# Expert output projection moved from plain fp32 to split fp32r products, with its weights staged and split during the cross-attention phase and SBUF buffers rearranged to fit

A Trainium2 kernel in raw Bass, reviewed for correctness before it was run.

## The reference

~~~python
import numpy as np
import jax
import jax.numpy as jnp
def _softmax(x, axis=-1):
    return jax.nn.softmax(x, axis=axis)
def _gelu(x):
    return jax.nn.gelu(x, approximate=True)
def _silu(x):
    return jax.nn.silu(x)
def _sigmoid(x):
    return jax.nn.sigmoid(x)
def _layernorm(x, axis=-1, eps=1e-05):
    m = jnp.mean(x, axis=axis, keepdims=True)
    v = jnp.var(x, axis=axis, keepdims=True)
    return (x - m) / jnp.sqrt(v + eps)
def _scatter_add(tgt, idx, src, axis=0):
    return tgt.at[idx].add(src)
def _segment_sum(src, seg, n):
    return jax.ops.segment_sum(src, seg, n)
kernel_name = 'mk_decoder_preln_d1_seqx_r8_de60f3'
def setup_inputs(seed: int=0):
    np.random.seed(seed)
    _w = jnp.asarray
    def _rec_inputs():
        import jax
        import jax.numpy as jnp
        _rk = jax.random.key(seed)
        x = 7.22e-05 + 1 * jax.random.normal(jax.random.fold_in(_rk, 1), (8, 128, 256), jnp.float32)
        _lenS = 128 - jax.random.randint(jax.random.fold_in(_rk, 7), (8,), 0, max(1, 128 // 4) + 1, jnp.int32)
        _lenS2 = 128 - jax.random.randint(jax.random.fold_in(_rk, 8), (8,), 0, max(1, 128 // 4) + 1, jnp.int32)
        _ctx_512P = jax.random.normal(jax.random.fold_in(_rk, 11), (8, 16, 64), jnp.float32)
        _ctx_512c = jax.random.dirichlet(jax.random.fold_in(_rk, 511), 0.3 * jnp.ones((16,), jnp.float32), (8, 128))
        _ctx_512t = jnp.einsum('bsk,bkd->bsd', _ctx_512c, _ctx_512P)
        _ctx_512t = _ctx_512t * jax.lax.rsqrt(jnp.mean(jnp.square(_ctx_512t)) + 1e-12) * 0.953939
        ctx_512 = -0.000514642 + 1.00011 * (_ctx_512t + 0.3 * jax.random.normal(jax.random.fold_in(_rk, 611), (8, 128, 64), jnp.float32))
        return (x, ctx_512)
    x, ctx_512 = _rec_inputs()
    def _L0_attn_setup():
        import jax, jax.numpy as jnp
        import numpy as np
        B, S, D = (2, 512, 256)
        H, DK, DV = (16, 128, 128)
        SEG = 64
        UPDATE = 'delta'
        CAUSAL = True
        key = jax.random.key(seed)
        ks = jax.random.split(key, 6)
        s = 0.02
        return {'x': jax.random.normal(ks[0], (B, S, D), jnp.float32), 'Wq': jax.random.normal(ks[1], (D, H * DK), jnp.float32) * s, 'Wk': jax.random.normal(ks[2], (D, H * DK), jnp.float32) * s, 'Wv': jax.random.normal(ks[3], (D, H * DV), jnp.float32) * s, 'Wo': jax.random.normal(ks[4], (H * DV, D), jnp.float32) * s, 'betas': jax.random.normal(ks[5], (1, H, 1, DV), jnp.float32)}
    _L0_attn_all = _L0_attn_setup()
    _L0_attn_in = {k: v for k, v in _L0_attn_all.items() if k in ('Wq', 'Wk', 'Wv', 'Wo', 'betas')}
    del _L0_attn_all
    def _L0_xattn_setup():
        import jax, jax.numpy as jnp
        import numpy as np
        B, S, H, NH, L = (2, 256, 256, 16, 64)
        HD = H // NH
        key = jax.random.key(seed)
        k1, k2, k3, k4, k5 = jax.random.split(key, 5)
        scale = 0.02
        return {'q': jax.random.normal(k1, (B, S, H), dtype=jnp.float32), 'latent_kv': jax.random.normal(k2, (B, S, L), dtype=jnp.float32), 'Wq': jax.random.normal(k3, (H, H), dtype=jnp.float32) * scale, 'Wkv_expand': jax.random.normal(k4, (2 * H, L), dtype=jnp.float32) * scale, 'Wout': jax.random.normal(k5, (H, H), dtype=jnp.float32) * scale}
    _L0_xattn_all = _L0_xattn_setup()
    _L0_xattn_in = {k: v for k, v in _L0_xattn_all.items() if k in ('Wq', 'Wkv_expand', 'Wout')}
    del _L0_xattn_all
    def _L0_ffn_setup():
        import jax, jax.numpy as jnp
        import numpy as np
        NUM_EXPERTS = 8
        TOP_K = 2
        EMB = 256
        MLP = 512
        B, S = (4, 128)
        key = jax.random.key(seed)
        ks = jax.random.split(key, 5)
        scale_x = 1.0
        return {'x': jax.random.normal(ks[0], (B, S, EMB), dtype=jnp.float32), 'gate_kernel': jax.random.normal(ks[1], (EMB, NUM_EXPERTS), dtype=jnp.float32) / np.sqrt(EMB), 'w0_kernel': jax.random.normal(ks[2], (NUM_EXPERTS, EMB, MLP), dtype=jnp.float32) / np.sqrt(EMB), 'w1_kernel': jax.random.normal(ks[3], (NUM_EXPERTS, EMB, MLP), dtype=jnp.float32) / np.sqrt(EMB), 'wo_kernel': jax.random.normal(ks[4], (NUM_EXPERTS, MLP, EMB), dtype=jnp.float32) / np.sqrt(MLP)}
    _L0_ffn_all = _L0_ffn_setup()
    _L0_ffn_in = {k: v for k, v in _L0_ffn_all.items() if k in ('gate_kernel', 'w0_kernel', 'w1_kernel', 'wo_kernel')}
    del _L0_ffn_all
    return {'x': x, 'ctx_512': ctx_512, 'L0_attn_Wq': _L0_attn_in['Wq'], 'L0_attn_Wk': _L0_attn_in['Wk'], 'L0_attn_Wv': _L0_attn_in['Wv'], 'L0_attn_Wo': _L0_attn_in['Wo'], 'L0_attn_betas': _L0_attn_in['betas'], 'L0_xattn_Wq': _L0_xattn_in['Wq'], 'L0_xattn_Wkv_expand': _L0_xattn_in['Wkv_expand'], 'L0_xattn_Wout': _L0_xattn_in['Wout'], 'L0_ffn_gate_kernel': _L0_ffn_in['gate_kernel'], 'L0_ffn_w0_kernel': _L0_ffn_in['w0_kernel'], 'L0_ffn_w1_kernel': _L0_ffn_in['w1_kernel'], 'L0_ffn_wo_kernel': _L0_ffn_in['wo_kernel']}
def reference(x, ctx_512, L0_attn_Wq, L0_attn_Wk, L0_attn_Wv, L0_attn_Wo, L0_attn_betas, L0_xattn_Wq, L0_xattn_Wkv_expand, L0_xattn_Wout, L0_ffn_gate_kernel, L0_ffn_w0_kernel, L0_ffn_w1_kernel, L0_ffn_wo_kernel):
    import jax
    import jax.numpy as jnp
    def _L0_attn_ref(x, Wq, Wk, Wv, Wo, betas):
        import jax, jax.numpy as jnp
        import numpy as np
        B, S, D = (2, 512, 256)
        H, DK, DV = (16, 128, 128)
        SEG = 64
        UPDATE = 'delta'
        CAUSAL = True
        Bsz, seq, _ = x.shape
        nseg = seq // SEG
        q = (x @ Wq).reshape(Bsz, seq, H, DK).transpose(0, 2, 1, 3)
        k = (x @ Wk).reshape(Bsz, seq, H, DK).transpose(0, 2, 1, 3)
        v = (x @ Wv).reshape(Bsz, seq, H, DV).transpose(0, 2, 1, 3)
        qs = q.reshape(Bsz, H, nseg, SEG, DK).transpose(2, 0, 1, 3, 4)
        ks_ = k.reshape(Bsz, H, nseg, SEG, DK).transpose(2, 0, 1, 3, 4)
        vs = v.reshape(Bsz, H, nseg, SEG, DV).transpose(2, 0, 1, 3, 4)
        causal_mask = jnp.tril(jnp.ones((SEG, SEG), bool))
        scale = DK ** 0.5
        beta = jax.nn.sigmoid(betas)
        def step(carry, seg):
            mem, z = carry
            qq, kk, vv = seg
            sigma_q = jax.nn.elu(qq) + 1.0
            scores = jnp.einsum('bhsk,bhtk->bhst', qq, kk) / scale
            if CAUSAL:
                scores = jnp.where(causal_mask, scores, -jnp.inf)
            att_dot = jax.nn.softmax(scores, axis=-1) @ vv
            att_mem = sigma_q @ mem / (sigma_q @ z)
            sigma_k = jax.nn.elu(kk) + 1.0
            if UPDATE == 'linear':
                mem_new = mem + jnp.einsum('bhsk,bhsv->bhkv', sigma_k, vv)
            else:
                delta = vv - sigma_k @ mem / (sigma_k @ z)
                mem_new = mem + jnp.einsum('bhsk,bhsv->bhkv', sigma_k, delta)
            z_new = z + sigma_k.sum(axis=-2, keepdims=True).transpose(0, 1, 3, 2)
            att = beta * att_mem + (1.0 - beta) * att_dot
            out = att.reshape(Bsz, SEG, H * DV) @ Wo
            return ((mem_new, z_new), out)
        mem0 = jnp.zeros((Bsz, H, DK, DV), x.dtype)
        z0 = jnp.ones((Bsz, H, DK, 1), x.dtype) / DK
        _, outs = jax.lax.scan(step, (mem0, z0), (qs, ks_, vs))
        return outs.transpose(1, 0, 2, 3).reshape(Bsz, seq, D)
    def _L0_xattn_ref(q, latent_kv, Wq, Wkv_expand, Wout):
        import jax, jax.numpy as jnp
        import numpy as np
        B, S, H, NH, L = (2, 256, 256, 16, 64)
        HD = H // NH
        b, sq, _ = q.shape
        sk = latent_kv.shape[1]
        qp = q @ Wq.T
        kv = latent_kv @ Wkv_expand.T
        k, v = jnp.split(kv, 2, axis=-1)
        qh = qp.reshape(b, sq, NH, HD).transpose(0, 2, 1, 3)
        kh = k.reshape(b, sk, NH, HD).transpose(0, 2, 1, 3)
        vh = v.reshape(b, sk, NH, HD).transpose(0, 2, 1, 3)
        inv_sqrt_d = 1.0 / jnp.sqrt(jnp.float32(HD))
        scores = jnp.einsum('bhqd,bhkd->bhqk', qh, kh) * inv_sqrt_d
        causal = jnp.tril(jnp.ones((sq, sk), dtype=bool))
        scores = jnp.where(causal, scores, jnp.finfo(scores.dtype).min)
        attn = jax.nn.softmax(scores, axis=-1)
        out = jnp.einsum('bhqk,bhkd->bhqd', attn, vh)
        out = out.transpose(0, 2, 1, 3).reshape(b, sq, H)
        return out @ Wout.T
    def _L0_ffn_ref(x, gate_kernel, w0_kernel, w1_kernel, wo_kernel):
        import jax, jax.numpy as jnp
        import numpy as np
        NUM_EXPERTS = 8
        TOP_K = 2
        EMB = 256
        MLP = 512
        B, S = (4, 128)
        gate_logits = jnp.einsum('bsd,de->bse', x, gate_kernel)
        top_k_weights, top_k_indices = jax.lax.top_k(gate_logits, TOP_K)
        top_k_weights = jax.nn.softmax(top_k_weights.astype(jnp.float32), axis=-1).astype(x.dtype)
        one_hot = jax.nn.one_hot(top_k_indices, NUM_EXPERTS, dtype=x.dtype)
        combine = jnp.einsum('bsk,bske->bse', top_k_weights, one_hot)
        h0 = jnp.einsum('bsd,edm->bsem', x, w0_kernel)
        h1 = jnp.einsum('bsd,edm->bsem', x, w1_kernel)
        inter = jax.nn.silu(h0) * h1
        out = jnp.einsum('bse,bsem,emd->bsd', combine, inter, wo_kernel)
        return out
    x = x + _L0_attn_ref(_layernorm(x, axis=-1), L0_attn_Wq, L0_attn_Wk, L0_attn_Wv, L0_attn_Wo, L0_attn_betas)
    x = x + _L0_xattn_ref(_layernorm(x, axis=-1), ctx_512, L0_xattn_Wq, L0_xattn_Wkv_expand, L0_xattn_Wout)
    x = x + _L0_ffn_ref(_layernorm(x, axis=-1), L0_ffn_gate_kernel, L0_ffn_w0_kernel, L0_ffn_w1_kernel, L0_ffn_wo_kernel)
    return x
_drawn_inputs = setup_inputs
def setup_inputs(seed=0):
    import zlib
    import numpy as np
    out = dict(_drawn_inputs(seed))
    spreads = {}
    factors = {'L0_attn_Wq': 3.777, 'L0_attn_Wk': 3.226, 'L0_xattn_Wq': 23.211}
    for name, (base, spread) in spreads.items():
        noise = np.random.default_rng([zlib.crc32(name.encode()), seed]).standard_normal(out[name].shape)
        drawn = base * np.exp(spread * noise) if base else spread * noise
        out[name] = jnp.asarray(drawn.astype(out[name].dtype))
    for name, factor in factors.items():
        out[name] = (out[name] * factor).astype(out[name].dtype)
    return out
~~~

## The kernel before

This version passed the check below.

Parts that the change does not touch are left out, as marked.

~~~python
from contextlib import ExitStack
import concourse.bass as bass
from concourse import mybir
F32 = mybir.dt.float32
F32R = mybir.dt.float32r
BF16 = mybir.dt.bfloat16
I32 = mybir.dt.int32
U32 = mybir.dt.uint32
ALU = mybir.AluOpType
ACT = mybir.ActivationFunctionType
AX = mybir.AxisListType
P = 128
BANK = 512
B, S, D = 8, 128, 256
KD = D // P
H, DK, SEG = 16, 128, 64
L = 64
NE = 8
HB = 4
HALVES = B // HB
TOK = HB * S
TURN = 4
GH = 2
NG = H // GH
LN_EPS = 1e-5
KV_BANKS = (0, 1, 6)
MASKED = -3.0e38
ATT_SCALE = 1.0 / float(DK) ** 0.5
class Core:
    def __init__(self, nc, ctx):
        self.nc, self.ctx = nc, ctx
        self.psum = ctx.enter_context(nc.psum_tensor("psum", [P, 8 * BANK], F32))
# ... lines 33 to 48 left out
    def sb(self, name, shape, dt, ctx=None):
        return (ctx or self.ctx).enter_context(self.nc.sbuf_tensor(name, shape, dt))
    def sem(self, name):
        return self.ctx.enter_context(self.nc.semaphore(name))
# ... lines 53 to 79 left out
def attention_phase(c, x, betas_t, wqk, wv, wo, ctx_t, xwq_t, xwkv_t, xwout_t, gate_w):
# ... lines 81 to 146 left out
    with nc.Block() as block:
# ... lines 148 to 209 left out
        def _(act):
# ... lines 211 to 228 left out
            def cross_copy(part):
                for i in range(4):
# ... lines 231 to 233 left out
                    act.wait_ge(kv_done, n + 1)
                    act.activation(out, c.bank[KV_BANKS[n % 3]][:, :], ACT.Copy).then_inc(kv_copied, 1)
            def evacuate_qk(n):
                act.wait_ge(proj_done, n * 2 + 1)
                act.activation(qk[:, 0:TOK], q_ps[:, :], ACT.Copy).then_inc(qk_ready, 1)
                act.wait_ge(proj_done, n * 2 + 2)
                act.activation(qk[:, TOK + SEG:2 * TOK + SEG], k_ps[:, :], ACT.Copy).then_inc(qk_ready, 1)
                if not (isinstance(n, int) and n == 0):
                    near_weights(n - 1)
# ... lines 243 to 245 left out
                act.activation(exp_neg[:, :, :, :], relu_neg[:, :, :, :], ACT.Exp, scale=-1.0).then_inc(expneg_ready, 1)
            def evacuate_values(fill, part, slot):
                act.wait_ge(v_done, fill + 1)
                act.activation(v_sb[:, slot, 2 * part:2 * part + 2, :], v_ps, ACT.Copy).then_inc(v_ready, 1)
            def transposed_x(half):
                for k in range(KD):
                    act.wait_ge(xt_done, half * KD + k + 1)
                    act.activation(xt_hi[:, k, half * TOK:(half + 1) * TOK], c.bank[4 + k][:, :], ACT.Copy).then_inc(xt_hi_ready, 1)
            split_qk(0, 0, 0)
            split_wv(0, 0)
# ... lines 256 to 263 left out
            def gate_products(h, n):
                act.wait_ge(att_done, n + 1)
                for i in range(2):
                    out = att[:, 2 * i:2 * i + 2, :, bass.ds(h, 1), :].rearrange("p b g h s -> p (h b) g s")
                    act.activation(out, att_ps[i][:, :, 0:2, :], ACT.Copy, scale=gate[:, 1, bass.ds(h, 1)]).then_inc(att_ready, 1)
            def step(s):
                if s.at(1, 0):
# ... lines 271 to 300 left out
        def _(dve):
# ... lines 302 to 305 left out
            dve.wait_ge(gate_exped, 2)
            dve.tensor_scalar(gate_exp[:, :, :], gate_exp[:, :, :], 1.0, None, ALU.add).then_inc(gate_made, 1)
            dve.wait_ge(gate_made, 1)
            dve.reciprocal(gate[:, :, :], gate_exp[:, :, :]).then_inc(gate_made, 1)
            for b in range(B):
                if b % HB == 0:
                    dve.wait_ge(x_loaded[b // HB], 16)
                dve.bn_stats(c.stats[:, b, :], c.x_sb[:, b, :]).then_inc(ln_chain, 1)
            for b in range(B):
                dve.wait_ge(ln_chain, b + 1)
# ... lines 316 to 320 left out
            def normalise(half):
                for b in range(half * HB, (half + 1) * HB):
                    dve.tensor_scalar(c.xn[:, b, :], c.x_sb[:, b, :], c.meanvar[:, b, 0:1], c.rstd[:, b:b + 1],
                                      ALU.subtract, ALU.mult).then_inc(xn_ready, 1)
            def transposed_x(half):
                for k in range(KD):
                    dve.wait_ge(xt_hi_ready, half * KD + k + 1)
                    hi = xt_hi[:, k, half * TOK:(half + 1) * TOK]
                    dve.tensor_tensor(xt_lo[:, k, half * TOK:(half + 1) * TOK], c.bank[4 + k][:, :], hi,
                                      ALU.subtract).then_inc(xt_lo_ready, 1)
            def sigma_of(n):
                dve.wait_ge(expneg_ready, n + 1)
# ... lines 333 to 339 left out
            def step(s):
# ... lines 341 to 345 left out
                dve.tensor_tensor(shifted[:, :, :], soft_ps, row_max[:, :].unsqueeze(2).to_broadcast([P, HB, SEG]),
                                  ALU.subtract).then_inc(shifted_ready, 1)
                dve.wait_ge(lin_done, s.n + 1)
                dve.tensor_reduce(sums[SEG:P, 1, :], lin_ps[SEG:P, :, :], AX.X, ALU.add)
# ... lines 350 to 354 left out
                if not s.at(0, 0):
                    dve.wait_ge(t_done, s.n)
                for seg in range(2):
                    rows = slice(seg * SEG, (seg + 1) * SEG)
                    dve.tensor_tensor(weights[rows, :, seg, :], probs[rows, :, :],
                                      inv[rows, 0, :].unsqueeze(2).to_broadcast([SEG, HB, SEG]), ALU.mult)
                dve.tensor_tensor(weights[SEG:P, :, 0, :], lin_ps[SEG:P, :, 0:SEG],
                                  inv[SEG:P, 1, :].unsqueeze(2).to_broadcast([SEG, HB, SEG]), ALU.mult).then_inc(weights_ready, 1)
                if s.looped or s.h > 0:
                    add_memory(s.h - 1, s.n - 1)
                if s.at(1, 0):
                    for b in range(HB):
                        add_output(b)
                dve.wait_ge(t_done, s.n + 1)
                dve.tensor_copy(weights_t[SEG:P, :, 0:2, :].rearrange("p b g s -> p b (g s)"), t_ps[SEG:P, :, :]).then_inc(wt_ready, 1)
                if not s.at(HALVES - 1, H - 1):
                    sigma_of(s.n + 1)
# ... lines 372 to 378 left out
            def add_output(b):
                dve.wait_ge(out_done, b + 1)
                rows = c.x_sb[:, b, :]
                dve.tensor_tensor(rows, rows, o_ps[b % 2], ALU.add).then_inc(x_added, 1)
            def normalise_for_cross(batches, n):
                for b in batches:
# ... lines 385 to 405 left out
        def _(pe):
            def transpose_x(half):
                for k in range(KD):
# ... lines 409 to 412 left out
                    last.then_inc(xt_done, 1)
            def split_product(out, left, right, pick_l, pick_r, start=True):
                n = 0
                for k in range(KD):
# ... lines 417 to 421 left out
            def project(n, half, slot, free):
                pe.wait_ge(qk_lo_ready, n + 1)
                toks = slice(half * TOK, (half + 1) * TOK)
                for i, out in enumerate((q_ps, k_ps)):
                    if free:
                        pe.wait_ge(qk_ready, n * 2 + i - 1)
                    split_product(out[:, :], (qk_hi, qk_lo), (xt_hi, xt_lo),
                                  lambda w, k: w[:, slot, (i * KD + k) * DK:(i * KD + k + 1) * DK],
                                  lambda t, k: t[:, k, toks]).then_inc(proj_done, 1)
            def project_values(fill, half, group, part, slot):
                pe.wait_ge(wv_lo_ready, group + 1)
                if not (isinstance(fill, int) and fill == 0):
# ... lines 434 to 454 left out
            def output(half):
                pe.wait_ge(wo_loaded, 16)
                pe.wait_ge(memory_added, (half + 1) * H)
                for b in range(HB):
# ... lines 459 to 467 left out
                    last.then_inc(out_done, 1)
            def cross_products(part):
                pe.wait_ge(kv_loaded, 32)
                pe.wait_ge(v_ready, HALVES * H)
# ... lines 472 to 493 left out
            def step(s):
# ... lines 495 to 500 left out
                for b in range(HB):
                    last = pe.transpose(t_ps[:, b, :], weights[:, b, :, :].rearrange("p g t -> p (g t)"), c.ident[:, :])
                last.then_inc(t_done, 1)
                if s.follows(2):
                    if s.at(0, H - 2):
# ... lines 506 to 531 left out
NX, HD = 16, 16
CROSS_SCALE = 1.0 / float(HD) ** 0.5
CH = NX // 2
ROWG = 32
def cross_phase(c):
# ... lines 537 to 563 left out
    y_ps = c.bank[7][:, KD * S:KD * S + D]
    sem = c.sem
    consts, v_zeroed, stats_made = sem("x_consts"), sem("x_v_zeroed"), sem("x_stats_made")
    xt_done, xt_ready = sem("x_xt_done"), sem("x_xt_ready")
    q_done, q_ready, sel_ready, padded = sem("x_q_done"), sem("x_q_ready"), sem("x_sel_ready"), sem("x_padded")
    s_done, max_ready, neg_ready = sem("x_s_done"), sem("x_max_ready"), sem("x_neg_ready")
    probs_ready, t_done, t_ready = sem("x_probs_ready"), sem("x_t_done"), sem("x_t_ready")
    var3_ready, std3_ready, ln3_chain, xn3_ready = sem("e_var_ready"), sem("e_std_ready"), sem("e_ln_chain"), sem("e_xn_ready")
    xt3_done, xt3_ready, logits_done = sem("e_xt_done"), sem("e_xt_ready"), sem("e_logits_done")
    inv_spread, t_first_ready = sem("x_inv_spread"), sem("x_t_first_ready")
    pv_done, inv_ready, heads_ready = sem("x_pv_done"), sem("x_inv_ready"), sem("x_heads_ready")
    it_done, it_ready, y_done, y_added = sem("x_it_done"), sem("x_it_ready"), sem("x_y_done"), sem("x_y_added")
    def chunk_heads(ch):
        return [(r * 4 + k * 2 + odd, 2 * ch + r, k, odd) for r in range(2) for k in range(KD) for odd in range(2)]
    def batches(eng, step):
        step(0, 0)
        step(1, 1)
        with eng.Fori(2, B - 1) as b:
            step(b, None)
        step(B - 1, B - 1)
    with nc.Block() as block:
        @block.sync
        def _(sp):
            c.load_experts(sp)
        @block.gpsimd
        def _(pool):
            pool.memset(mask[:, :, :], 0.0).then_inc(consts, 1)
            pool.memset(v_pad[:, :, :], 0.0).then_inc(v_zeroed, 1)
            pool.memset(parity[:, :], 0.0).then_inc(consts, 1)
            pool.wait_ge(v_zeroed, 1)
            pool.wait_ge(consts, 2)
            pool.affine_select(out=mask[:, :, :], in_=mask[:, :, :], compare_op=ALU.is_ge, fill=MASKED, base=0,
                               pattern=[[0, 4], [-1, S]], channel_multiplier=1).then_inc(consts, 1)
            n = 3
            for odd in range(2):
                col = parity[:, odd:odd + 1]
                for start in range(HD * odd, P, 2 * HD):
                    for base, fill in ((start, 1.0), (start + HD, 0.0)):
                        if base < P:
                            pool.wait_ge(consts, n)
                            pool.affine_select(out=col, in_=col, compare_op=ALU.is_gt, fill=fill, base=base,
                                               pattern=[[0, 1]], channel_multiplier=-1).then_inc(consts, 1)
                            n += 1
            c.n_x_consts = n
            pool.wait_ge(consts, n)
        @block.scalar
        def _(act):
            for i in range(4):
                act.wait_ge(q_done, i + 1)
                act.activation(q_t[:, i // 2, (i % 2) * BANK:(i % 2 + 1) * BANK], c.bank[4 + i][:, :], ACT.Copy).then_inc(q_ready, 1)
            def step(b, static):
                for ch in range(2):
                    u = 2 * b + ch
                    act.wait_ge(neg_ready, u + 1)
                    if not static == 0:
                        act.wait_ge(t_done, u - 1)
                        act.wait_ge(inv_ready, b)
                    for place, group, k, odd in chunk_heads(ch):
# ... lines 622 to 626 left out
            def copy_weights(u, ch, first):
                act.wait_ge(t_done, u + 1)
                if not first:
                    act.wait_ge(pv_done, u - 1)
                act.activation(probs_t[:, ch, CH // 2:CH, :], t_ps[:, CH // 2:CH, :], ACT.Copy).then_inc(t_ready, 1)
            batches(act, step)
            copy_weights(2 * B - 1, 1, False)
            def std_of(some, n):
                act.wait_ge(var3_ready, n)
                act.activation(c.std[:, some], c.meanvar[:, some, 1], ACT.Sqrt, bias=c.eps[:, :]).then_inc(std3_ready, 1)
            std_of(slice(0, B - 1), 1)
            for i in range(B // 2):
                if i == 1:
                    std_of(slice(B - 1, B), 2)
                act.wait_ge(xt3_done, i + 1)
                act.activation(xn_t[:, :, 2 * i * S:2 * (i + 1) * S], xt_ps[i], ACT.Copy).then_inc(xt3_ready, 1)
        @block.vector
        def _(dve):
            def pad_values(b):
                values = v_sb[:, bass.ds(b, 1), :].rearrange("p b (g o d) -> p (b g) o d", o=2, d=HD)
                out = v_pad[:, :, :].rearrange("p (g o) n -> p g (o n)", o=2)
# ... lines 648 to 653 left out
            for i in range(4):
                dve.wait_ge(xt_done, i + 1)
                dve.tensor_copy(xn_t[:, i % 2, (i // 2) * BANK:(i // 2 + 1) * BANK], c.bank[i][:, :]).then_inc(xt_ready, 1)
            def select(b, ch):
                rows = slice(2 * ch * ROWG, 2 * (ch + 1) * ROWG)
                at = bass.ds(b * S, S)
                for odd in range(2):
                    dve.tensor_scalar(q_sel[rows, odd, :, :], q_t[rows, :, at], parity[rows, odd:odd + 1], None, ALU.mult)
                dve.tensor_copy(k_sel[rows, :, :], k_t[rows, :, at]).then_inc(sel_ready, 1)
            dve.wait_ge(q_ready, 4)
            dve.wait_ge(consts, c.n_x_consts)
            select(0, 0)
            select(0, 1)
            def step(b, static):
                for ch in range(2):
# ... lines 669 to 672 left out
                    if not (static == 0):
                        dve.wait_ge(probs_ready, u - 1)
                    dve.tensor_scalar(neg_max[:, ch, :], row_max[:, ch, :], -CROSS_SCALE, None, ALU.mult).then_inc(neg_ready, 1)
                    if ch == 0 and static != 0:
                        invert_sums(b - 1)
# ... lines 678 to 686 left out
            def copy_weights(u, ch, first):
                dve.wait_ge(t_done, u + 1)
                if not first:
                    dve.wait_ge(pv_done, u - 1)
                dve.tensor_copy(probs_t[:, ch, 0:CH // 2, :], t_ps[:, 0:CH // 2, :]).then_inc(t_first_ready, 1)
            def invert_sums(b):
                dve.wait_ge(probs_ready, 2 * b + 2)
# ... lines 694 to 698 left out
            def normalise(b):
# ... lines 700 to 702 left out
                dve.wait_ge(pv_done, 2 * b + 2)
                wait_past(dve, y_done, b)
                dve.tensor_tensor(heads_t[:, :, :], ht_ps, inv_t[:, :, :], ALU.mult).then_inc(heads_ready, 1)
            def add_output(b):
                dve.wait_ge(y_done, b + 1)
                rows = c.x_sb[:, bass.ds(b, 1), :].rearrange("p b d -> p (b d)")
                dve.tensor_tensor(rows, rows, y_ps, ALU.add).then_inc(y_added, 1)
                dve.wait_ge(y_added, b + 1)
                dve.bn_stats(c.stats[:, bass.ds(b, 1), :].rearrange("p b n -> p (b n)"), rows).then_inc(stats_made, 1)
            batches(dve, step)
            invert_sums(B - 1)
# ... lines 714 to 720 left out
            def layernorm(b):
                dve.tensor_scalar(c.xn[:, b, :], c.x_sb[:, b, :], c.meanvar[:, b, 0:1], c.rstd[:, b:b + 1],
                                  ALU.subtract, ALU.mult).then_inc(xn3_ready, 1)
            dve.wait_ge(std3_ready, 1)
            dve.reciprocal(c.rstd[:, 0:B - 1], c.std[:, 0:B - 1]).then_inc(ln3_chain, 1)
# ... lines 726 to 740 left out
        def _(pe):
# ... lines 742 to 746 left out
            for i in range(4):
                pe.wait_ge(xt_ready, 2 * (i % 2) + 2)
                for k in range(KD):
                    last = pe.matmul(c.bank[4 + i][:, :], wq[:, k, (i // 2) * P:(i // 2 + 1) * P],
                                     xn_t[:, k, (i % 2) * BANK:(i % 2 + 1) * BANK], start=k == 0, stop=k == KD - 1)
                last.then_inc(q_done, 1)
            pe.wait_ge(q_ready, 4)
            pe.wait_ge(consts, c.n_x_consts)
# ... lines 755 to 766 left out
            def weigh(b, ch):
                pe.wait_ge(t_ready, 2 * b + ch + 1)
                pe.wait_ge(t_first_ready, 2 * b + ch + 1)
                if ch == 0:
# ... lines 771 to 778 left out
            def transpose_weights(b, ch, first):
                pe.wait_ge(probs_ready, 2 * b + ch + 1)
                if not first:
                    pe.wait_ge(t_ready, 2 * b + ch)
                    pe.wait_ge(t_first_ready, 2 * b + ch)
                for place in range(CH):
                    last = pe.transpose(t_ps[:, place, :], probs[:, ch, place, :], c.ident[:, :])
                last.then_inc(t_done, 1)
            def transpose_inverse(b):
                pe.wait_ge(inv_spread, b + 1)
# ... lines 789 to 792 left out
            def project(b):
                pe.wait_ge(heads_ready, b + 1)
                for k in range(KD):
                    last = pe.matmul(y_ps, heads_t[:, k, :], wout[:, k, :], start=k == 0, stop=k == KD - 1)
                last.then_inc(y_done, 1)
            scores(0, 0, True)
            def step(b, static):
# ... lines 800 to 829 left out
                if i > 0:
                    choose(i - 1)
            choose(B // 2 - 1).then_inc(logits_done, 1)
    phase.close()
M = 512
KM = M // P
TOPK = 2
PICKS = TOPK * B
TILES = (TOPK * B * S + NE * (P - 1)) // P
EW = 2 * KD * M + KM * D
def expert_phase(c, xn_dram, picks_dram, out):
    nc = c.nc
    phase = ExitStack()
    def sb(name, shape, dt):
        return c.sb(name, shape, dt, phase)
    xn, logits = c.xn, c.logits
    iota_i = sb("e_iota_i", [P, P + 1], I32)
    iota = sb("e_iota", [P, P + 1], F32)
    tile_start = sb("e_tile_start", [P, TILES + 1], F32)
# ... lines 849 to 871 left out
    row_hot = sb("e_row_hot", [P, PICKS, P], BF16)
    pick = sb("e_pick", [P, TILES], F32)
    wrap = sb("e_wrap", [P, TILES], F32)
    spare = sb("e_spare", [P, TILES], F32)
    token_f = sb("e_token_f", [P, TILES], F32)
    token_row = sb("e_token_row", [P, TILES], U32)
    pick_row = sb("e_pick_row", [P, TILES], U32)
    ended = sb("e_ended", [1, TILES, NE], F32)
    owner_f = sb("e_owner_f", [1, TILES], F32)
    owner = sb("e_owner", [1, TILES], I32)
    x_rows = sb("e_x_rows", [P, 2, D], F32)
    x_cols = sb("e_x_cols", [P, 2, KD, P], F32)
    silu = sb("e_silu", [P, 2, M], F32)
    inner = sb("e_inner", [P, 2, M], F32)
    inner_t = sb("e_inner_t", [P, 2, KM, P], F32)
    y_rows = sb("e_y_rows", [P, 2, D], F32)
    picked = sb("e_picked", [P, TOPK, B, D], F32)
    x_ps = c.bank[0][:, 0:KD * P].rearrange("p (k t) -> p k t", k=KD)
    t_ps = c.bank[1].rearrange("p (m t) -> p m t", m=KM)
    y_ps = [c.bank[2][:, 0:D], c.bank[3][:, 0:D]]
    h_ps = [(c.bank[4], c.bank[5]), (c.bank[6], c.bank[7])]
    rank_ps = c.bank[1][:, 0:(B + 1) * NE].rearrange("p (b e) -> p b e", b=B + 1)
    invert_ps = c.bank[2][:, 0:3 * TILES].rearrange("p (q t) -> p q t", q=3)
    sem = c.sem
    consts, iota_made = sem("e_consts"), sem("e_iota_made")
    route, diff_ready, ratio_ready = sem("e_route"), sem("e_diff_ready"), sem("e_ratio_ready")
    either_ready, counts_done = sem("e_either_ready"), sem("e_counts_done")
    xn_stored, hot_ready, inverted = sem("e_xn_stored"), sem("e_hot_ready"), sem("e_inverted")
    tokens_known, picks_known, owner_known = sem("e_tokens_known"), sem("e_picks_known"), sem("e_owner_known")
    x_loaded = [sem(f"e_x_loaded{i}") for i in range(2)]
    y_stored = [sem(f"e_y_stored{i}") for i in range(2)]
    x_done, x_ready = sem("e_x_done"), sem("e_x_ready")
    h_done, silu_ready, inner_ready = sem("e_h_done"), sem("e_silu_ready"), sem("e_inner_ready")
    t_done, t_ready, y_done, y_ready = sem("e_t_done"), sem("e_t_ready"), sem("e_y_done"), sem("e_y_ready")
    gathered = [sem(f"e_gathered{i}") for i in range(B)]
    mixed, out_stored = sem("e_mixed"), sem("e_out_stored")
    def tiles(eng, step):
        for slot in range(2):
            step(slot, slot, 0, TILES - 1 - slot)
        with eng.Fori(1, (TILES - 3) // 2) as pair:
            for slot in range(2):
                step(pair * 2 + slot, slot, pair, None)
        for tile in range(TILES - 3, TILES):
            step(tile, tile % 2, tile // 2, TILES - 1 - tile)
    def more(left, n):
        return left is None or left >= n
    with nc.Block() as block:
        @block.sync
        def _(sp):
            sp.dma_start(xn_dram.rearrange("(b p) d -> p b d", p=P), xn[:, :, :]).then_inc(xn_stored, 16)
            for slot in range(2):
                sp.wait_ge(y_stored[slot], 16 * ((TILES + 1 - slot) // 2))
            picks = picks_dram[0:PICKS * P, :].rearrange("(k b p) d -> p k b d", k=TOPK, b=B)
            for b in range(B):
                sp.dma_start(picked[:, :, b, :], picks[:, :, b, :]).then_inc(gathered[b], 16)
            for b in range(B):
                sp.wait_ge(mixed, TOPK * (b - b % 2) + 3 + b % 2)
                sp.dma_start(out[b], c.x_sb[:, b, :]).then_inc(out_stored, 16)
            sp.wait_ge(out_stored, 16 * B)
        @block.gpsimd
        def _(pool):
            pool.memset(ones[:, :], 1.0).then_inc(consts, 1)
            pool.memset(before[:, :], 1.0).then_inc(consts, 1)
            pool.wait_ge(consts, 2)
# ... lines 936 to 948 left out
            def store(tile):
                slot = tile % 2
                pool.wait_ge(y_ready, tile + 1)
                pool.indirect_dma_start(out=picks_dram, out_offset=bass.IndirectOffsetOnAxis(ap=pick_row[:, tile:tile + 1], axis=0),
                                        in_=y_rows[:, slot, :], in_offset=None).then_inc(y_stored[slot], 16)
            load(0)
            load(1)
# ... lines 956 to 964 left out
        def _(act):
            act.wait_ge(diff_ready, 1)
            act.activation(ratio[:, :], diff[:, :], ACT.Exp).then_inc(ratio_ready, 1)
            def columns(tile, slot):
                act.wait_ge(x_done, tile + 1)
                act.activation(x_cols[:, slot, :, :], x_ps, ACT.Copy).then_inc(x_ready, 1)
            def silu_of(tile, slot):
                act.wait_ge(h_done, tile * 2 + 1)
                act.activation(silu[:, slot, :], h_ps[slot][0], ACT.Silu).then_inc(silu_ready, 1)
            columns(0, 0)
            columns(1, 1)
            silu_of(0, 0)
            def step(tile, slot, pair, left):
                act.wait_ge(t_done, tile + 1)
                act.activation(inner_t[:, slot, :, :], t_ps, ACT.Copy).then_inc(t_ready, 1)
                if more(left, 2):
                    columns(tile + 2, slot)
                if more(left, 1):
                    silu_of(tile + 1, 1 - slot)
            tiles(act, step)
        @block.vector
        def _(dve):
            n_route = [0]
            def chained(instruction):
# ... lines 989 to 1002 left out
            chained(last)
            dve.tensor_tensor(diff[:, :], top[:, :, 1], top[:, :, 0], ALU.subtract).then_inc(diff_ready, 1)
            chained(dve.tensor_copy(chosen_id[:, :, :], top_idx[:, :, 0:TOPK]))
            ids = iota[:, 0:NE].unsqueeze(1).to_broadcast([P, B, NE])
# ... lines 1007 to 1034 left out
            dve.tensor_tensor(in_tile[:, :, 1, :], in_tile[:, :, 2, :], iota[:, 0:PICKS].unsqueeze(2).to_broadcast([P, PICKS, TILES]),
                              ALU.mult)
            for k in range(TOPK):
                some = slice(k * B, (k + 1) * B)
                dve.tensor_tensor(row_hot[:, some, :], iota[:, 0:P].unsqueeze(1).to_broadcast([P, B, P]),
                                  at_row[:, some].unsqueeze(2).to_broadcast([P, B, P]), ALU.is_equal).then_inc(hot_ready, 1)
            chained(dve.tensor_tensor(ended[:, :, :], end_tile[0:1, :].unsqueeze(1).to_broadcast([1, TILES, NE]),
                                      iota[0:1, 0:TILES].unsqueeze(2).to_broadcast([1, TILES, NE]), ALU.is_le))
            chained(dve.tensor_reduce(owner_f[:, :], ended[:, :, :], AX.X, ALU.add))
            chained(dve.tensor_scalar(owner_f[:, :], owner_f[:, :], float(NE - 1), float(EW), ALU.min, ALU.mult))
            dve.tensor_copy(owner[:, :], owner_f[:, :]).then_inc(owner_known, 1)
            dve.wait_ge(inverted, 1)
            chained(dve.tensor_scalar(wrap[:, :], invert_ps[:, 1, :], float(B), -float(B * S), ALU.is_ge, ALU.mult))
            chained(dve.tensor_scalar(pick[:, :], invert_ps[:, 1, :], float(P), None, ALU.mult))
            chained(dve.tensor_tensor(pick[:, :], pick[:, :], invert_ps[:, 0, :], ALU.add))
            chained(dve.tensor_tensor(token_f[:, :], pick[:, :], wrap[:, :], ALU.add))
            dve.tensor_copy(token_row[:, :], token_f[:, :]).then_inc(tokens_known, 1)
            chained(dve.tensor_scalar(spare[:, :], invert_ps[:, 2, :], -1.0, 1.0, ALU.mult, ALU.add))
            chained(dve.tensor_tensor(spare[:, :], spare[:, :], spare_row[:, :], ALU.mult))
            chained(dve.tensor_tensor(spare[:, :], spare[:, :], pick[:, :], ALU.add))
            dve.tensor_copy(pick_row[:, :], spare[:, :]).then_inc(picks_known, 1)
            def gated(tile, slot):
                dve.wait_ge(h_done, tile * 2 + 2)
                dve.wait_ge(silu_ready, tile + 1)
                dve.tensor_tensor(inner[:, slot, :], h_ps[slot][1], silu[:, slot, :], ALU.mult).then_inc(inner_ready, 1)
            gated(0, 0)
            def step(tile, slot, pair, left):
                if more(left, 1):
                    gated(tile + 1, 1 - slot)
                dve.wait_ge(y_done, tile + 1)
                wait_past(dve, y_stored[slot], pair * 16)
                dve.tensor_copy(y_rows[:, slot, :], y_ps[slot]).then_inc(y_ready, 1)
            tiles(dve, step)
            for b in range(0, B, 2):
                for k in range(TOPK):
                    for i in range(2):
                        if k == 0:
                            dve.wait_ge(gathered[b + i], 16)
                        else:
                            dve.wait_ge(mixed, TOPK * b + i + 1)
                        dve.scalar_tensor_tensor(out=c.x_sb[:, b + i, :], in0=picked[:, k, b + i, :], scalar=share[:, k, b + i:b + i + 1],
                                                 in1=c.x_sb[:, b + i, :], op0=ALU.mult, op1=ALU.add).then_inc(mixed, 1)
        @block.tensor
        def _(pe):
            pe.wait_ge(consts, 3)
            pe.wait_ge(either_ready, 1)
            pe.matmul(rank_ps, before[:, :], either[:, :, :], start=True, stop=False, skip_group_check=True)
            for b in range(B):
                last = pe.matmul(rank_ps[:, b + 1:B + 1, :], ones[:, :], either[:, b:b + 1, :].to_broadcast([P, B - b, NE]),
                                 start=False, stop=b == B - 1, skip_group_check=True)
            last.then_inc(counts_done, 1)
            for n in range(PICKS):
                if n % B == 0:
                    pe.wait_ge(hot_ready, n // B + 1)
                last = pe.matmul(invert_ps, row_hot[:, n, :], in_tile[:, n, :, :], start=n == 0, stop=n == PICKS - 1)
            last.then_inc(inverted, 1)
            def expert_of(tile):
                return pe.value_load(owner[0:1, bass.ds(tile, 1)], min_val=0, max_val=(NE - 1) * EW)
            def columns(tile, slot, pair, first):
                pe.wait_ge(x_loaded[slot], pair * 16 + 16)
                if not first:
                    pe.wait_ge(x_ready, tile)
                for k in range(KD):
                    last = pe.transpose(x_ps[:, k, :], x_rows[:, slot, k * P:(k + 1) * P], c.ident[:, :])
                last.then_inc(x_done, 1)
            def expand(tile, slot, i, at):
                if i == 0:
                    pe.wait_ge(x_ready, tile + 1)
                for k in range(KD):
                    last = pe.matmul(h_ps[slot][i], x_cols[:, slot, k, :], c.expert_w[:, bass.ds(at + (i * KD + k) * M, M)],
                                     start=k == 0, stop=k == KD - 1)
                last.then_inc(h_done, 1)
            def transpose_inner(tile, slot):
                pe.wait_ge(inner_ready, tile + 1)
                wait_past(pe, t_ready, tile)
                for m in range(KM):
                    last = pe.transpose(t_ps[:, m, :], inner[:, slot, m * P:(m + 1) * P], c.ident[:, :])
                last.then_inc(t_done, 1)
            def reduce(tile, slot, pair, at):
                pe.wait_ge(t_ready, tile + 1)
                wait_past(pe, y_ready, pair * 2)
                for m in range(KM):
                    last = pe.matmul(y_ps[slot], inner_t[:, slot, m, :], c.expert_w[:, bass.ds(at + 2 * KD * M + m * D, D)],
                                     start=m == 0, stop=m == KM - 1)
                last.then_inc(y_done, 1)
            pe.wait_ge(owner_known, 1)
            pe.wait_ge(picks_known, 1)
            pe.wait_ge(c.experts_loaded, 16 * NE)
            columns(0, 0, 0, True)
            at = expert_of(0)
            for i in range(2):
                expand(0, 0, i, at)
            columns(1, 1, 0, False)
            def step(tile, slot, pair, left):
                if more(left, 1):
                    at_next = expert_of(tile + 1)
                    expand(tile + 1, 1 - slot, 0, at_next)
                transpose_inner(tile, slot)
                if more(left, 2):
                    columns(tile + 2, slot, pair + 1, False)
                if more(left, 1):
                    expand(tile + 1, 1 - slot, 1, at_next)
                reduce(tile, slot, pair, expert_of(tile))
            tiles(pe, step)
    phase.close()
def decoder_layer(nc, x, betas_t, wqk, wv, wo, ctx_t, xwq_t, xwkv_t, xwout_t, gate_w, expert_w, out):
    xn_dram = nc.dram_tensor("xn_dram", (B * S, D), F32, kind="Internal").ap()
    picks_dram = nc.dram_tensor("picks_dram", ((PICKS + TILES) * P, D), F32, kind="Internal").ap()
    with ExitStack() as ctx:
        c = Core(nc, ctx)
        c.experts_loaded = c.sem("experts_loaded")
        attention_phase(c, x, betas_t, wqk, wv, wo, ctx_t, xwq_t, xwkv_t, xwout_t, gate_w)
        c.expert_w = c.sb("expert_w", [P, NE * EW], F32)
        def load_experts(sp):
            for e in range(NE):
                sp.dma_start(c.expert_w[:, e * EW:(e + 1) * EW], expert_w[e]).then_inc(c.experts_loaded, 16)
        c.load_experts = load_experts
        cross_phase(c)
        expert_phase(c, xn_dram, picks_dram, out)
def kernel(x, ctx_512, L0_attn_Wq, L0_attn_Wk, L0_attn_Wv, L0_attn_Wo, L0_attn_betas, L0_xattn_Wq, L0_xattn_Wkv_expand,
           L0_xattn_Wout, L0_ffn_gate_kernel, L0_ffn_w0_kernel, L0_ffn_w1_kernel, L0_ffn_wo_kernel):
    import numpy as np
    import concourse.bacc as bacc
    from concourse.bass_utils import run_bass_kernel_spmd
    def laid(a):
        return np.ascontiguousarray(a)
    def rows(w):
        w = np.asarray(w)
        lead = w.shape[:-2]
# ... lines 1164 to 1168 left out
    arrays = {
        "x": laid(x),
        "betas_t": laid(np.asarray(L0_attn_betas).reshape(H, DK).T),
        "wqk": laid(np.concatenate([rows(by_head(L0_attn_Wq, 1)), rows(by_head(L0_attn_Wk, 1))], axis=-1)),
        "wv": laid(rows(by_head(L0_attn_Wv, GH)[[*range(NG), 0]])),
        "wo": laid(np.asarray(L0_attn_Wo).reshape(H, DK, D)),
        "ctx_t": laid(np.asarray(ctx_512).transpose(0, 2, 1)),
        "xwq_t": laid(np.asarray(L0_xattn_Wq).T),
        "xwkv_t": laid(np.asarray(L0_xattn_Wkv_expand).T),
        "xwout_t": laid(np.asarray(L0_xattn_Wout).T),
        "gate_w": laid(L0_ffn_gate_kernel),
        "expert_w": laid(np.concatenate([rows(L0_ffn_w0_kernel), rows(L0_ffn_w1_kernel), rows(L0_ffn_wo_kernel)], axis=-1)),
    }
    nc = bacc.Bacc("TRN2", target_bir_lowering=False, num_devices=1)
    args = [nc.dram_tensor(f"in_{name}", a.shape, mybir.dt.from_np(a.dtype), kind="ExternalInput").ap() for name, a in arrays.items()]
    out = nc.dram_tensor("out_0", (B, S, D), F32, kind="ExternalOutput").ap()
    decoder_layer(nc, *args, out)
    r = run_bass_kernel_spmd(nc, [{f"in_{name}": a for name, a in arrays.items()}], core_ids=[0])
    return r.results[0]["out_0"]
~~~

## The change

The change replaces the fp32 matmuls of the expert down-projection with three fp32r products: high×high, high×low and low×high. During cross attention, sync loads `wo` expert by expert into the idle `xn_t` buffer, and gpsimd splits each into `expert_wo_hi` and `expert_wo_lo`. In the expert phase ScalarE writes the rounded transposed activation and VectorE writes its remainder. To pay for the extra weight storage, the gathered rows reuse `c.v` and `c.k_t`, and the owner table holds one offset for each weight layout.

~~~diff
--- before.py
+++ after.py
@@ -569,8 +569,10 @@
     s_done, max_ready, neg_ready = sem("x_s_done"), sem("x_max_ready"), sem("x_neg_ready")
     probs_ready, t_done, t_ready = sem("x_probs_ready"), sem("x_t_done"), sem("x_t_ready")
     var3_ready, std3_ready, ln3_chain, xn3_ready = sem("e_var_ready"), sem("e_std_ready"), sem("e_ln_chain"), sem("e_xn_ready")
     xt3_done, xt3_ready, logits_done = sem("e_xt_done"), sem("e_xt_ready"), sem("e_logits_done")
+    wo_loaded = [sem(f"e_wo_loaded{i}") for i in range(2)]
+    wo_hi_ready, wo_split = sem("e_wo_hi_ready"), sem("e_wo_split")
     inv_spread, t_first_ready = sem("x_inv_spread"), sem("x_t_first_ready")
     pv_done, inv_ready, heads_ready = sem("x_pv_done"), sem("x_inv_ready"), sem("x_heads_ready")
     it_done, it_ready, y_done, y_added = sem("x_it_done"), sem("x_it_ready"), sem("x_y_done"), sem("x_y_added")
     def chunk_heads(ch):
@@ -584,8 +586,13 @@
     with nc.Block() as block:
         @block.sync
         def _(sp):
             c.load_experts(sp)
+            sp.wait_ge(q_done, 4)
+            for e in range(NE):
+                if e >= 2:
+                    sp.wait_ge(wo_split, e - 1)
+                sp.dma_start(xn_t[:, e % 2, :], c.expert_wo[e]).then_inc(wo_loaded[e % 2], 16)
         @block.gpsimd
         def _(pool):
             pool.memset(mask[:, :, :], 0.0).then_inc(consts, 1)
             pool.memset(v_pad[:, :, :], 0.0).then_inc(v_zeroed, 1)
@@ -605,8 +612,14 @@
                                                pattern=[[0, 1]], channel_multiplier=-1).then_inc(consts, 1)
                             n += 1
             c.n_x_consts = n
             pool.wait_ge(consts, n)
+            for e in range(NE):
+                cols = slice(e * OW, (e + 1) * OW)
+                pool.wait_ge(wo_loaded[e % 2], 16 * (e // 2 + 1))
+                pool.tensor_copy(c.expert_wo_hi[:, cols], xn_t[:, e % 2, :]).then_inc(wo_hi_ready, 1)
+                pool.wait_ge(wo_hi_ready, e + 1)
+                pool.tensor_tensor(c.expert_wo_lo[:, cols], xn_t[:, e % 2, :], c.expert_wo_hi[:, cols], ALU.subtract).then_inc(wo_split, 1)
         @block.scalar
         def _(act):
             for i in range(4):
                 act.wait_ge(q_done, i + 1)
@@ -634,8 +647,9 @@
             def std_of(some, n):
                 act.wait_ge(var3_ready, n)
                 act.activation(c.std[:, some], c.meanvar[:, some, 1], ACT.Sqrt, bias=c.eps[:, :]).then_inc(std3_ready, 1)
             std_of(slice(0, B - 1), 1)
+            act.wait_ge(wo_split, NE)
             for i in range(B // 2):
                 if i == 1:
                     std_of(slice(B - 1, B), 2)
                 act.wait_ge(xt3_done, i + 1)
@@ -835,9 +849,9 @@
 KM = M // P
 TOPK = 2
 PICKS = TOPK * B
 TILES = (TOPK * B * S + NE * (P - 1)) // P
-EW = 2 * KD * M + KM * D
+EW, OW = 2 * KD * M, KM * D
 def expert_phase(c, xn_dram, picks_dram, out):
     nc = c.nc
     phase = ExitStack()
     def sb(name, shape, dt):
@@ -877,16 +891,17 @@
     token_row = sb("e_token_row", [P, TILES], U32)
     pick_row = sb("e_pick_row", [P, TILES], U32)
     ended = sb("e_ended", [1, TILES, NE], F32)
     owner_f = sb("e_owner_f", [1, TILES], F32)
-    owner = sb("e_owner", [1, TILES], I32)
+    owner = sb("e_owner", [1, 2, TILES], I32)
     x_rows = sb("e_x_rows", [P, 2, D], F32)
     x_cols = sb("e_x_cols", [P, 2, KD, P], F32)
     silu = sb("e_silu", [P, 2, M], F32)
     inner = sb("e_inner", [P, 2, M], F32)
-    inner_t = sb("e_inner_t", [P, 2, KM, P], F32)
+    inner_hi = sb("e_inner_hi", [P, 2, KM, P], F32R)
+    inner_lo = sb("e_inner_lo", [P, 2, KM, P], F32R)
     y_rows = sb("e_y_rows", [P, 2, D], F32)
-    picked = sb("e_picked", [P, TOPK, B, D], F32)
+    picked = [c.v, c.k_t[:, :, :].rearrange("p k n -> p (k n)").rearrange("p (b d) -> p b d", b=B)]
     x_ps = c.bank[0][:, 0:KD * P].rearrange("p (k t) -> p k t", k=KD)
     t_ps = c.bank[1].rearrange("p (m t) -> p m t", m=KM)
     y_ps = [c.bank[2][:, 0:D], c.bank[3][:, 0:D]]
     h_ps = [(c.bank[4], c.bank[5]), (c.bank[6], c.bank[7])]
@@ -901,9 +916,9 @@
     x_loaded = [sem(f"e_x_loaded{i}") for i in range(2)]
     y_stored = [sem(f"e_y_stored{i}") for i in range(2)]
     x_done, x_ready = sem("e_x_done"), sem("e_x_ready")
     h_done, silu_ready, inner_ready = sem("e_h_done"), sem("e_silu_ready"), sem("e_inner_ready")
-    t_done, t_ready, y_done, y_ready = sem("e_t_done"), sem("e_t_ready"), sem("e_y_done"), sem("e_y_ready")
+    t_done, t_ready, t_lo_ready, y_done, y_ready = sem("e_t_done"), sem("e_t_ready"), sem("e_t_lo_ready"), sem("e_y_done"), sem("e_y_ready")
     gathered = [sem(f"e_gathered{i}") for i in range(B)]
     mixed, out_stored = sem("e_mixed"), sem("e_out_stored")
     def tiles(eng, step):
         for slot in range(2):
@@ -922,9 +937,10 @@
             for slot in range(2):
                 sp.wait_ge(y_stored[slot], 16 * ((TILES + 1 - slot) // 2))
             picks = picks_dram[0:PICKS * P, :].rearrange("(k b p) d -> p k b d", k=TOPK, b=B)
             for b in range(B):
-                sp.dma_start(picked[:, :, b, :], picks[:, :, b, :]).then_inc(gathered[b], 16)
+                for k in range(TOPK):
+                    sp.dma_start(picked[k][:, b, :], picks[:, k, b, :]).then_inc(gathered[b], 16)
             for b in range(B):
                 sp.wait_ge(mixed, TOPK * (b - b % 2) + 3 + b % 2)
                 sp.dma_start(out[b], c.x_sb[:, b, :]).then_inc(out_stored, 16)
             sp.wait_ge(out_stored, 16 * B)
@@ -975,9 +991,11 @@
             columns(1, 1)
             silu_of(0, 0)
             def step(tile, slot, pair, left):
                 act.wait_ge(t_done, tile + 1)
-                act.activation(inner_t[:, slot, :, :], t_ps, ACT.Copy).then_inc(t_ready, 1)
+                if left != TILES - 1:
+                    wait_past(act, y_done, tile - 1)
+                act.activation(inner_hi[:, slot, :, :], t_ps, ACT.Copy).then_inc(t_ready, 1)
                 if more(left, 2):
                     columns(tile + 2, slot)
                 if more(left, 1):
                     silu_of(tile + 1, 1 - slot)
@@ -1040,10 +1058,12 @@
                                   at_row[:, some].unsqueeze(2).to_broadcast([P, B, P]), ALU.is_equal).then_inc(hot_ready, 1)
             chained(dve.tensor_tensor(ended[:, :, :], end_tile[0:1, :].unsqueeze(1).to_broadcast([1, TILES, NE]),
                                       iota[0:1, 0:TILES].unsqueeze(2).to_broadcast([1, TILES, NE]), ALU.is_le))
             chained(dve.tensor_reduce(owner_f[:, :], ended[:, :, :], AX.X, ALU.add))
-            chained(dve.tensor_scalar(owner_f[:, :], owner_f[:, :], float(NE - 1), float(EW), ALU.min, ALU.mult))
-            dve.tensor_copy(owner[:, :], owner_f[:, :]).then_inc(owner_known, 1)
+            chained(dve.tensor_scalar(owner_f[:, :], owner_f[:, :], float(NE - 1), float(OW), ALU.min, ALU.mult))
+            dve.tensor_copy(owner[:, 1, :], owner_f[:, :])
+            chained(dve.tensor_scalar(owner_f[:, :], owner_f[:, :], float(EW // OW), None, ALU.mult))
+            dve.tensor_copy(owner[:, 0, :], owner_f[:, :]).then_inc(owner_known, 1)
             dve.wait_ge(inverted, 1)
             chained(dve.tensor_scalar(wrap[:, :], invert_ps[:, 1, :], float(B), -float(B * S), ALU.is_ge, ALU.mult))
             chained(dve.tensor_scalar(pick[:, :], invert_ps[:, 1, :], float(P), None, ALU.mult))
             chained(dve.tensor_tensor(pick[:, :], pick[:, :], invert_ps[:, 0, :], ALU.add))
@@ -1058,8 +1078,10 @@
                 dve.wait_ge(silu_ready, tile + 1)
                 dve.tensor_tensor(inner[:, slot, :], h_ps[slot][1], silu[:, slot, :], ALU.mult).then_inc(inner_ready, 1)
             gated(0, 0)
             def step(tile, slot, pair, left):
+                dve.wait_ge(t_ready, tile + 1)
+                dve.tensor_tensor(inner_lo[:, slot, :, :], t_ps, inner_hi[:, slot, :, :], ALU.subtract).then_inc(t_lo_ready, 1)
                 if more(left, 1):
                     gated(tile + 1, 1 - slot)
                 dve.wait_ge(y_done, tile + 1)
                 wait_past(dve, y_stored[slot], pair * 16)
@@ -1068,12 +1090,12 @@
             for b in range(0, B, 2):
                 for k in range(TOPK):
                     for i in range(2):
                         if k == 0:
-                            dve.wait_ge(gathered[b + i], 16)
+                            dve.wait_ge(gathered[b + i], 16 * TOPK)
                         else:
                             dve.wait_ge(mixed, TOPK * b + i + 1)
-                        dve.scalar_tensor_tensor(out=c.x_sb[:, b + i, :], in0=picked[:, k, b + i, :], scalar=share[:, k, b + i:b + i + 1],
+                        dve.scalar_tensor_tensor(out=c.x_sb[:, b + i, :], in0=picked[k][:, b + i, :], scalar=share[:, k, b + i:b + i + 1],
                                                  in1=c.x_sb[:, b + i, :], op0=ALU.mult, op1=ALU.add).then_inc(mixed, 1)
         @block.tensor
         def _(pe):
             pe.wait_ge(consts, 3)
@@ -1087,10 +1109,10 @@
                 if n % B == 0:
                     pe.wait_ge(hot_ready, n // B + 1)
                 last = pe.matmul(invert_ps, row_hot[:, n, :], in_tile[:, n, :, :], start=n == 0, stop=n == PICKS - 1)
             last.then_inc(inverted, 1)
-            def expert_of(tile):
-                return pe.value_load(owner[0:1, bass.ds(tile, 1)], min_val=0, max_val=(NE - 1) * EW)
+            def expert_of(tile, part, width):
+                return pe.value_load(owner[0:1, part, bass.ds(tile, 1)], min_val=0, max_val=(NE - 1) * width)
             def columns(tile, slot, pair, first):
                 pe.wait_ge(x_loaded[slot], pair * 16 + 16)
                 if not first:
                     pe.wait_ge(x_ready, tile)
@@ -1105,47 +1127,55 @@
                                      start=k == 0, stop=k == KD - 1)
                 last.then_inc(h_done, 1)
             def transpose_inner(tile, slot):
                 pe.wait_ge(inner_ready, tile + 1)
-                wait_past(pe, t_ready, tile)
+                wait_past(pe, t_lo_ready, tile)
                 for m in range(KM):
                     last = pe.transpose(t_ps[:, m, :], inner[:, slot, m * P:(m + 1) * P], c.ident[:, :])
                 last.then_inc(t_done, 1)
             def reduce(tile, slot, pair, at):
                 pe.wait_ge(t_ready, tile + 1)
                 wait_past(pe, y_ready, pair * 2)
                 for m in range(KM):
-                    last = pe.matmul(y_ps[slot], inner_t[:, slot, m, :], c.expert_w[:, bass.ds(at + 2 * KD * M + m * D, D)],
-                                     start=m == 0, stop=m == KM - 1)
+                    for wo in (c.expert_wo_hi, c.expert_wo_lo):
+                        pe.matmul(y_ps[slot], inner_hi[:, slot, m, :], wo[:, bass.ds(at + m * D, D)],
+                                  start=m == 0 and wo is c.expert_wo_hi, stop=False)
+                pe.wait_ge(t_lo_ready, tile + 1)
+                for m in range(KM):
+                    last = pe.matmul(y_ps[slot], inner_lo[:, slot, m, :], c.expert_wo_hi[:, bass.ds(at + m * D, D)],
+                                     start=False, stop=m == KM - 1)
                 last.then_inc(y_done, 1)
             pe.wait_ge(owner_known, 1)
             pe.wait_ge(picks_known, 1)
             pe.wait_ge(c.experts_loaded, 16 * NE)
             columns(0, 0, 0, True)
-            at = expert_of(0)
+            at = expert_of(0, 0, EW)
             for i in range(2):
                 expand(0, 0, i, at)
             columns(1, 1, 0, False)
             def step(tile, slot, pair, left):
                 if more(left, 1):
-                    at_next = expert_of(tile + 1)
+                    at_next = expert_of(tile + 1, 0, EW)
                     expand(tile + 1, 1 - slot, 0, at_next)
                 transpose_inner(tile, slot)
                 if more(left, 2):
                     columns(tile + 2, slot, pair + 1, False)
                 if more(left, 1):
                     expand(tile + 1, 1 - slot, 1, at_next)
-                reduce(tile, slot, pair, expert_of(tile))
+                reduce(tile, slot, pair, expert_of(tile, 1, OW))
             tiles(pe, step)
     phase.close()
-def decoder_layer(nc, x, betas_t, wqk, wv, wo, ctx_t, xwq_t, xwkv_t, xwout_t, gate_w, expert_w, out):
+def decoder_layer(nc, x, betas_t, wqk, wv, wo, ctx_t, xwq_t, xwkv_t, xwout_t, gate_w, expert_w, expert_wo, out):
     xn_dram = nc.dram_tensor("xn_dram", (B * S, D), F32, kind="Internal").ap()
     picks_dram = nc.dram_tensor("picks_dram", ((PICKS + TILES) * P, D), F32, kind="Internal").ap()
     with ExitStack() as ctx:
         c = Core(nc, ctx)
         c.experts_loaded = c.sem("experts_loaded")
         attention_phase(c, x, betas_t, wqk, wv, wo, ctx_t, xwq_t, xwkv_t, xwout_t, gate_w)
         c.expert_w = c.sb("expert_w", [P, NE * EW], F32)
+        c.expert_wo_hi = c.sb("expert_wo_hi", [P, NE * OW], F32R)
+        c.expert_wo_lo = c.sb("expert_wo_lo", [P, NE * OW], F32R)
+        c.expert_wo = expert_wo
         def load_experts(sp):
             for e in range(NE):
                 sp.dma_start(c.expert_w[:, e * EW:(e + 1) * EW], expert_w[e]).then_inc(c.experts_loaded, 16)
         c.load_experts = load_experts
@@ -1176,9 +1206,10 @@
         "xwq_t": laid(np.asarray(L0_xattn_Wq).T),
         "xwkv_t": laid(np.asarray(L0_xattn_Wkv_expand).T),
         "xwout_t": laid(np.asarray(L0_xattn_Wout).T),
         "gate_w": laid(L0_ffn_gate_kernel),
-        "expert_w": laid(np.concatenate([rows(L0_ffn_w0_kernel), rows(L0_ffn_w1_kernel), rows(L0_ffn_wo_kernel)], axis=-1)),
+        "expert_w": laid(np.concatenate([rows(L0_ffn_w0_kernel), rows(L0_ffn_w1_kernel)], axis=-1)),
+        "expert_wo": laid(rows(L0_ffn_wo_kernel)),
     }
     nc = bacc.Bacc("TRN2", target_bir_lowering=False, num_devices=1)
     args = [nc.dram_tensor(f"in_{name}", a.shape, mybir.dt.from_np(a.dtype), kind="ExternalInput").ap() for name, a in arrays.items()]
     out = nc.dram_tensor("out_0", (B, S, D), F32, kind="ExternalOutput").ap()
~~~

## The check

The check is the build for the chip, then a run in the instruction-level simulator with its race detector on. The run must end, and the outputs must be finite and agree with the reference within bounds. The ways it can end:

A. it passes
B. a data race: two accesses to the same memory (SBUF, PSUM or DRAM) that nothing orders, a PSUM bank conflict among them
C. a semaphore race: a wait that different increments can meet, or an increment or clear that is not ordered with a wait and can change what the wait sees
D. deadlock or hang: instructions wait on each other for ever, whether the build finds the cycle, the simulator stops, or the run times out
E. NaN or inf turns up in an output or on the way
F. wrong values: finite, but they differ from the reference by more than the check allows
G. a read of memory that was never written or still holds another tile's data, or an access out of bounds
H. the build refuses the kernel: no space, an operand or instruction that the hardware rules do not allow, or a check of the builder such as low-precision accumulation
I. the chip stops the program with an error

## The review, before the run

**Staging through `xn_t`.** The earlier readers are the four query products. `sp.wait_ge(q_done, 4)` covers them, and through `xt_ready` the VectorE writes before them.
- The slots alternate. Load `e` waits for `wo_split >= e - 1`, so load 2 follows split 0 and load 7 follows split 5.
- `wo_loaded[e % 2]` must reach `16 * (e // 2 + 1)`, and each semaphore has only one load in flight.
- The subtraction reads the high half after `pool.wait_ge(wo_hi_ready, e + 1)`, which is needed because Pool program order is not a barrier.
- ScalarE rewrites `xn_t` for the gate only after `act.wait_ge(wo_split, NE)`. Neither sync nor gpsimd waits on that late ScalarE work, so there is no cycle.

**`inner_hi`, `inner_lo`, `t_ps`.** ScalarE reads bank 1 after `t_done`. VectorE reads it after `t_ready`, so the two reads do not collide. PE transposes the next tile only after `wait_past(pe, t_lo_ready, tile)`.
- `inner_hi[slot]` is rewritten for tile t after `y_done >= t - 1`. That means reduce(t-2) is finished, and it had itself waited for the VectorE remainder.
- At tile 0 the guard `left != TILES - 1` skips the wait (22 against 22). At tile 1 the count is 0.
- `inner_lo[slot]` is rewritten after VectorE waited for `y_done >= t` in the previous step.

**Deadlock.** In step t PE issues the first half of expand(t+1), transpose(t), columns(t+2), the second half of expand(t+1), then reduce(t). VectorE does remainder(t), gated(t+1), then the copy of y(t). The remainder needs only transpose(t) and the ScalarE copy. Reduce waits for the remainder and never for a later VectorE operation. TILES is 23; tiles 0–1, 2–19 and 20–22 all keep these counts.

**PSUM group.** `start` is true only for m = 0 with the high weight, and `stop` only on the last low×high product. Banks 2 and 3 alternate, and the wait `y_ready >= pair * 2` still covers their reuse.

**Offsets.** OW = 1024 and EW = 2048. Part 1 holds owner×1024 and part 0 twice that, within the `value_load` limits 7168 and 14336. The last slice ends at 7168 + 768 + 256 = 8192, exactly NE·OW.

**`owner_f`.** It is copied and then overwritten in place with no wait between, a write after a read on one in-order engine. The read-after-write steps are chained. The uncounted copy into `owner[:, 1, :]` precedes the increment of `owner_known`, the same pattern as `in_tile` before `hot_ready`. A strict detector is the only worry.

**`picked`.** `c.v` and `c.k_t` were last used in the previous block. The old code already relied on block boundaries, since sync stores `xn` with no wait. `k_t` regroups as 2·1024 = 8·256. Each `gathered[b]` takes two DMAs and the wait is 32.

**Numerics.** Only low×low is dropped. This is the split that attention already uses, and all 8192 columns of both weight halves are written.

**Least trust: space and dtypes.** Persistent weights grow from 96 to 128 KiB per partition. My estimate for the cross phase is about 38 KiB of core buffers plus 42–43 KiB of its own, so about 208 KiB in all. The Trainium skill's SBUF page puts usable space at about 208 KiB, so this is very close. The expert phase trades 16 KiB of `picked` for 4 KiB and sits nearer 204 KiB. The unseen declarations decide this. They must also make `xn_t`, `c.v` and `c.k_t` float32, because the skill's DMA page allows a casting DMA only from gpsimd. The single unsplit `xn_t` feeding both the query and gate products, and the separate `k_sel` and `v_pad` copies, point to float32. Staging in `xn_t` and reusing `c.v` suggest that the budget was counted.

A 70%, B 7%, C 2%, D 2%, E 1%, F 4%, G 2%, H 11%, I 1%.

Forecast: A

## The result

The version passed the check.

## Why

Both versions passed. No run with a part removed is shown, so each slip named below is reasoned from the code and not run.

**Staging in `xn_t`.** Sync loads the first expert only after `sp.wait_ge(q_done, 4)`, when the last query product that reads the buffer is complete. Load `e` then waits for `wo_split` to reach `e - 1`, which means split `e - 2`, the last user of that slot, is done. The count rises only on the subtraction, the slot's second reader, and that follows `pool.wait_ge(wo_hi_ready, e + 1)`. Had the copy carried the `wo_split` increment, a load could overwrite words that the subtraction still reads.

**The handover back to ScalarE.** The gate's transposed activations go into the same `xn_t`. `act.wait_ge(wo_split, NE)` holds the first of those copies until all eight splits are done. Without it nothing visible orders ScalarE's writes against Pool's reads. The wait closes no cycle: the new sync code needs only `q_done` and `wo_split`, and the new Pool code only `wo_loaded` and its own increments.

**Bank 1 with a second reader.** `t_ps` is now read by ScalarE and then by VectorE. VectorE starts after `dve.wait_ge(t_ready, tile + 1)`, so the two reads do not overlap. PE transposes again only after `wait_past(pe, t_lo_ready, tile)`. The old `t_ready` count would not by itself cover VectorE's read. In this code reduce(t-1), earlier in PE's order, has already waited for the same `t_lo_ready` count, so the new wait states an edge that PE's order also gives.

**The activation slots.** `inner_hi[slot]` for tile t was last used by reduce(t-2). `wait_past(act, y_done, tile - 1)` asks for t - 1 finished reductions, exactly that one. Its VectorE reader is covered too, because reduce(t-2) waits for `t_lo_ready`. Before `inner_lo` is written for tile t, the previous VectorE step has waited for `y_done` to reach t.

**The accumulation group.** Twelve products per tile share one group. `start=m == 0 and wo is c.expert_wo_hi` is true once. With plain `m == 0`, the high×low product would have overwritten the first high×high product. `stop` falls only on the last low×high product.

**Offsets.** `owner[:, 1, :]` holds expert × 1024 and `owner[:, 0, :]` twice that, matching OW and EW. The last `wo` slice ends at column 8192, which is NE·OW. Using one offset for both layouts would, for every expert but 0, have read the wrong columns or run past the end of the `wo` tensors.

**Gathered rows.** Each `gathered[b]` now receives two DMAs, and VectorE waits for `16 * TOPK`. The old 16 could have been met by a mixture of increments from both DMAs.

**Space.** Persistent weights rise from 96 to 128 KiB per partition. Staging in `xn_t` avoids another 8 KiB, and placing `picked` in `c.v` and `c.k_t` removes 16 KiB. The build accepted the total.

The evidence does not settle the spare SBUF, the numerical margin, or the bodies of `wait_past` and `chained`, which are left out. The pass does show that the uncounted copy into `owner[:, 1, :]`, and the in-place rewrite of `owner_f` after it, were accepted.

## On a chip

Not run on a chip. The Trainium skill's VectorE page reports stale same-engine reads on trn2 where no semaphore separates dependent instructions; the new dependent steps on `owner_f` go through `chained`, whose body is left out, so that point rests on the helper. Nothing shown says whether the simulator's fp32r arithmetic equals the chip's, so the error of the three-product split there remains open.

## The review in hindsight

The forecast was right. The deciding step was to count the new second reader through: VectorE reads bank 1 after `t_ready`, PE waits for `t_lo_ready`, and ScalarE's `y_done >= t - 1` is the reduction that last used the same slot. With the staging loop counted over all eight experts and the offsets bounded at 8192, no ordering or indexing fault was left in the changed lines.

The review rightly named space and dtypes as the least trusted place and gave the build refusal its second largest chance. The total of "about 208 KiB" is weaker than it looks, because most of the declarations behind it are left out. What the printed code supports is the growth: 32 KiB in the cross phase, and 20 KiB net in the expert phase.

One claim goes further than the code shows. "This is the split that attention already uses" fits the `qk_hi`, `qk_lo`, `xt_hi` and `xt_lo` operands, but the loop body of `split_product` is left out, so whether it also drops low×low cannot be read. The numerics therefore rested on an analogy, and only the run confirmed them.

## What to carry to other kernels

When a buffer gains a second reader, move the overwriting engine's wait to the semaphore of the last reader, and check that the last reader is itself ordered after the first.
When an idle buffer is borrowed for staging, check three edges: its old readers before the first load, each slot's last reader before the next load, and the last staged read before the old owner writes again.
When one accumulation group is split into several products, `start` may be true on only the first matmul issued.
When a transfer becomes two DMAs on one semaphore, raise the wait to the sum of both, since a smaller count can be met by increments from either.
